# A change to a kernel

A Trainium2 kernel in raw Bass. Each change is traced through the code before it is run; then its result is given, and at the end why.

## The inputs

The reference program's inputs, by name, type and shape:

~~~text
x: float32 [2, 2048, 512]
ctx_1024: float32 [2, 77, 512]
L0_attn_Wz: float32 [4, 512, 128]
L0_attn_bz: float32 [4, 128]
L0_attn_Wh: float32 [4, 512, 128]
L0_attn_bh: float32 [4, 128]
L0_attn_Wg: float32 [512, 512]
L0_attn_bg: float32 [512]
L0_xattn_Wq: float32 [512, 512]
L0_xattn_bq: float32 [512]
L0_xattn_Wk: float32 [512, 512]
L0_xattn_bk: float32 [512]
L0_xattn_Wv: float32 [512, 512]
L0_xattn_bv: float32 [512]
L0_xattn_Wo: float32 [512, 512]
L0_xattn_bo: float32 [512]
L0_ffn_gate_W: float32 [512, 4]
L0_ffn_gate_b: float32 [4]
L0_ffn_W1: float32 [4, 512, 512]
L0_ffn_b1: float32 [4, 512]
L0_ffn_g1: float32 [4, 512]
L0_ffn_be1: float32 [4, 512]
L0_ffn_W2: float32 [4, 512, 512]
L0_ffn_b2: float32 [4, 512]
L0_ffn_g2: float32 [4, 512]
L0_ffn_be2: float32 [4, 512]
~~~

## The kernel

This version passes the check below. Parts that the changes do not touch are left out, as marked.

~~~python
from contextlib import ExitStack
import numpy as np
import concourse.bass as bass
from concourse import mybir
F32, F32R, I32 = mybir.dt.float32, mybir.dt.float32r, mybir.dt.int32
ACT = mybir.ActivationFunctionType
ALU = mybir.AluOpType
AX = mybir.AxisListType
P = 128
B, S, D = 2, 2048, 512
T = B * S
KC = D // P
CH = 512
TPC = CH // P
NCH = T // CH
NT = T // P
CPB = S // CH
NH, DH = 16, 32
HPG = P // DH
SK = 77
GK = HPG * SK
U = 3
UK = -(-GK // U)
NE = 4
EPS = 1e-5
NEG = -(2.0 ** 99)
NSLOT = 2 * T // P + NE - 1
# ... lines 28 to 36 left out
def need(engine, semaphore, value):
    if isinstance(value, int) and value <= 0:
        return
    engine.wait_ge(semaphore, value)
def need_alone(engine, semaphore, value, passed):
    need(engine, semaphore, value)
    engine.sem_inc(passed, 1)
def decoder_layer(nc, io, out, scratch_kind="Internal"):
    ctx = ExitStack()
    with ctx:
# ... lines 47 to 54 left out
        x1_d = dram("x1_rows", [T, D], F32)
        xf_d = dram("xf_rows", [T + P, D], F32)
        slots_d = dram("slot_table", [NE * REG, 2], I32)
        vb_d = dram("v_blocks", [B, 2 * KC * U, UK, P], F32)
        ws_d = dram("expert_parts", [2 * NE, P, 2, KC, D], F32)
        x_v = io["x"].rearrange("b (c j p) f -> (b c) p j f", j=TPC, p=P)
        x1_v = x1_d.rearrange("(c j p) f -> c p j f", j=TPC, p=P)
        xf_v = xf_d[0:T, :].rearrange("(n p) f -> n p f", p=P)
        out_v = out[0:T, :].rearrange("(n p) f -> n p f", p=P)
# ... lines 64 to 66 left out
        def r_at(kb, n):
            return R[:, int(kb * KB_):int(kb * KB_) + n]
        def f_at(kb, n):
            return F[:, int(kb * KB_):int(kb * KB_) + n]
        def w_at(kb):
            return r_at(kb, 2 * KC * D).rearrange("p (a k f) -> p a k f", a=2, k=KC)
# ... lines 73 to 77 left out
        w_stage = r_at(132, 2 * D).rearrange("p (a f) -> p a f", a=2)
        zeros_r = r_at(132, 4 * KB_)
        ctxT = r_at(100, 2 * KC * B * SK).rearrange("p (a k n) -> p a k n", a=2, k=KC)
        v_r = r_at(116, B * 2 * D).rearrange("p (b a f) -> p b a f", b=B, a=2)
        ring = f_at(0, 3 * TPC * D).rearrange("p (r j f) -> p r j f", r=3, j=TPC)
        xn = f_at(24, TPC * D).rearrange("p (j f) -> p j f", j=TPC)
        za = f_at(32, 2 * CH).rearrange("p (i t) -> p i t", i=2)
        zb = f_at(36, 2 * CH).rearrange("p (i t) -> p i t", i=2)
        hT = f_at(40, KC * CH).rearrange("p (m t) -> p m t", m=KC)
        gate = f_at(48, 2 * CH).rearrange("p (i t) -> p i t", i=2)
        ghT = f_at(52, KC * CH).rearrange("p (m t) -> p m t", m=KC)
        w_raw = f_at(60, 2 * D).rearrange("p (i f) -> p i f", i=2)
        raw = [f_at(24 + 8 * i, KC * D).rearrange("p (k f) -> p k f", k=KC) for i in range(5)]
        ctx_rows = f_at(8, B * D).rearrange("p (b f) -> p b f", b=B)
        v_rows = f_at(12, B * D).rearrange("p (b f) -> p b f", b=B)
        bv_rows = f_at(16, D)
        prow = f_at(20, P)[0:NROWS]
        tab0 = f_at(18, TABW * 2).bitcast(I32).rearrange("p (n w) -> p n w", w=2)
        x1T, qT, outT = (w_at(16 * i) for i in range(3))
        pT = r_at(100, 2 * U * CH).rearrange("p (a u t) -> p a u t", a=2, u=U)
        vblk = r_at(112, 2 * KC * U * P).rearrange("p (a m u f) -> p a m u f", a=2, m=KC, u=U)
        mask_r = r_at(124, CPB * GK).rearrange("p (s g) -> p s g", s=CPB)
        ident_r = r_at(130, P)
        x1n = xn
        pb = [f_at(32 + 5 * i, TPC * GK).rearrange("p (j g) -> p j g", j=TPC) for i in range(2)]
        xf = f_at(50, TPC * D).rearrange("p (j f) -> p j f", j=TPC)
        base = f_at(58, 2 * D).rearrange("p (i f) -> p i f", i=2)
        xfT = f_at(42, TPC * KC * P).rearrange("p (j k t) -> p j k t", j=TPC, k=KC)
        bo_rows = f_at(62, D)
        weights = r_at(0, 4 * NE * KC * D).rearrange("p (e w a k f) -> p e w a k f", e=NE, w=2, a=2, k=KC)
# ... lines 108 to 118 stand in the diff
        before = sb("before", [P, P], F32)
        ones = sb("ones", [P, P], F32)
        causal = sb("causal", [P, SK], F32)
        tie = sb("tie", [P, NE, NE], F32)
        region0 = sb("region0", [P, NE], F32)
        tok_i = sb("token_ints", [P, TPC], I32)
        tok = sb("tokens", [P, TPC], F32)
        half = sb("minus_half", [P, TPC], F32)
        gate_w = sb("gate_w", [P, KC, NE], F32)
        gate_b = sb("gate_b", [P, NE], F32)
        smax = sb("score_max", [P, TPC * HPG], F32)
        nmax = sb("score_shift", [P, 2, TPC * HPG], F32)
        ssum = sb("score_sum", [P, 2, TPC * HPG], F32)
        srec = sb("score_rec", [P, 2, TPC * HPG], F32)
        st3 = sb("ln3_stats", [P, TPC, 6], F32)
        mv3 = sb("ln3_mean_var", [P, TPC, 2], F32)
        ve3 = sb("ln3_var_eps", [P, TPC], F32)
        rs3 = sb("ln3_rstd", [P, TPC], F32)
        gs = sb("gate_scores", [P, TPC, NE], F32)
        gcmp = sb("gate_compare", [P, 2, TPC, NE, NE], F32)
        rank = sb("gate_rank", [P, TPC, NE], F32)
# ... lines 140 to 148 left out
        slot_ix = sb("slot_rows", [P, 2, TPC], I32)
        payload = sb("slot_payload", [P, TPC, 2, 2], I32)
        plan_e = sb("plan_experts", [P, NSLOT + 3], I32)
        plan_row = sb("plan_rows", [P, NSLOT], I32)
        plan_pair = sb("plan_pairs", [P, (NSLOT + 1) // 2], I32)
# ... lines 154 to 157 left out
        tile_int = sb("tile_ints", [P, EARLY], I32)
        total = sb("expert_totals", [P, NE], F32)
        total_i = sb("expert_total_ints", [P, NE], I32)
# ... lines 161 to 164 left out
        gix = [sb(f"gather_rows{i}", [P, 1], I32) for i in range(2)]
        six = [sb(f"scatter_rows{i}", [P, 1], I32) for i in range(2)]
# ... lines 167 to 178 left out
        mean2 = sb("ln2_mean", [P, NT], F32)
        ve2 = sb("ln2_var_eps", [P, NT], F32)
        rs2 = sb("ln2_rstd", [P, NT], F32)
# ... lines 182 to 187 left out
        g_bank = [ps[:, i, :] for i in (6, 7)]
        cx_bank, m1_bank, m2_bank = ([ps[:, i, :] for i in pair] for pair in ((2, 4), (3, 6), (1, 7)))
        ch_bank = ps[:, 5, :]
        (const_ready, prow_in, ptr_done, pcol_ready, ctx_in, wk_in, wv_in, wz_in, wh_in, wg_in, bv_in,
         w_hi, w_lo, ctxT_done, ctxT_hi, ctxT_lo, k_done, k_hi, k_lo, v_done, v_ready, v_hi, v_lo,
         zero_out, vb_out, kzero, pool_step, dve_passed, pool_passed) = sems(
            "const_ready prow_in ptr_done pcol_ready ctx_in wk_in wv_in wz_in wh_in wg_in bv_in "
            "w_hi w_lo ctxT_done ctxT_hi ctxT_lo k_done k_hi k_lo v_done v_ready v_hi v_lo "
            "zero_out vb_out kzero pool_step dve_passed pool_passed")
        (x_in, ln1_stat, ln1_aggr, ln1_eps, ln1_rstd, xn_ready, a_t_done, xnT_hi, a_t_read, z_done,
         h_done, z_ready, b_ready, a_ready, h_ready, carry_ready, hT_hi, hT_lo, g_done, gate_ready, gh_ready,
         x1_out, ln2_stat, ln2_aggr, ln2_eps, ln2_rstd, split_hi, split_lo, split_out) = sems(
            "x_in ln1_stat ln1_aggr ln1_eps ln1_rstd xn_ready a_t_done xnT_hi a_t_read z_done "
            "h_done z_ready b_ready a_ready h_ready carry_ready hT_hi hT_lo g_done gate_ready gh_ready "
            "x1_out ln2_stat ln2_aggr ln2_eps ln2_rstd split_hi split_lo split_out")
        (consts_done, tok_ready, gw_in, bo_in, x1_in, vb_in, mask_ready, x1n_ready, x1b_ready, b_t_done, x1T_hi, b_t_read,
         mm_done, mm_read, qT_hi, s_done, s_read, smax_ready, shift_ready, p_rec, p_ready, pT_hi, outT_hi,
         ln3_stat, ln3_aggr, ln3_eps, ln3_rstd, xf_ready, base_ready, gs_ready, route, route_exp,
         scattered, prefill_ready, prefill_out) = sems(
            "consts_done tok_ready gw_in bo_in x1_in vb_in mask_ready x1n_ready x1b_ready b_t_done x1T_hi b_t_read "
# ... lines 208 to 217 stand in the diff
        slots_in = [sem(f"slots_in{i}") for i in range(2)]
        gix_ready, six_ready = sems("gix_ready six_ready")
        gathered = [sem(f"gathered{i}") for i in range(2)]
        added = [sem(f"added{i}") for i in range(2)]
        split_in = [sem(f"split_in{i}") for i in range(2)]
        xf_out = [sem(f"xf_out{i}") for i in range(TPC)]
        base_out = [sem(f"base_out{i}") for i in range(2)]
        def t_group(c):
            return 0 if isinstance(c, int) and c == 0 else 8 * c - 4
        def tg_group(c):
            return 8 * (NCH - 1) + 4 if isinstance(c, int) and c == NCH - 1 else 8 * c + 8
        A_T_GROUPS = 8 * NCH
        T_ORDER = "p00 p01 p02 x0 x1 x2 x3 p10 p11 p12 xf0 xf1 p20 p21 p22 xf2 xf3 p30 p31 p32".split()
        MM_ORDER = "o0 o1 r o2 v0 o3 q0 v1 q1 q2 v2 q3 g v3".split()
        LEAD = {id(T_ORDER): "x0 x1 x2 x3".split(), id(MM_ORDER): "q0 q1 q2 q3".split()}
        TAIL = {id(T_ORDER): "xf0 xf1 xf2 xf3".split(), id(MM_ORDER): "o0 o1 r o2 o3 g t".split()}
        def groups_of(order, c):
            if isinstance(c, int) and not 0 <= c < NCH:
                return [(g, i % 2) for i, g in enumerate((LEAD if c < 0 else TAIL)[id(order)])]
            n = c if isinstance(c, int) else 2
            return [(g, i % 2) for i, g in enumerate(order) if not (
                n == 0 and (g[0] in "go" or g[:2] == "xf") or n < 2 and g == "r"
                or n == NCH - 1 and (g[0] == "q" or g in ("x0", "x1", "x2", "x3")))]
        def in_front(order, c):
            if isinstance(c, int):
# ... lines 243 to 246 left out
        def t_num(c, name):
            return in_front(T_ORDER, c) + index_in(T_ORDER, c, name)
# ... lines 249 to 252 left out
        def last_in_bank(order, c, name):
            before_c = c - 1 if isinstance(c, int) else 1 if len(groups_of(order, 1)) == len(order) else 2
            own = groups_of(order, c)
            at = index_in(order, c, name)
            older = [] if isinstance(c, int) and c < 0 else groups_of(order, before_c)
# ... lines 258 to 264 left out
        def slot3(c):
            return ring[:, (c + NCH) % 3] if isinstance(c, int) else ring[:, bass.ds((c + NCH) % 3, 1)].rearrange(
                "p r j f -> p (r j) f")
        def expert_at(engine, i):
            return engine.value_load(plan_e[0:1, bass.ds(i, 1)], min_val=0, max_val=NE - 1)
        def experts_around(engine, n):
            packed = engine.value_load(plan_pair[0:1, bass.ds(n, 1)], min_val=0, max_val=NE ** 6 - 1)
            return [packed % NE] + [packed // NE ** k % NE for k in range(1, 5)] + [packed // NE ** 5]
        def tiles_of(engine, tile):
            for i in range(4):
                around = [expert_at(engine, t) if t >= 0 else None for t in range(i - 2, i + 3)]
                tile(i // 2, i % 2, around, NSLOT - 1 - i)
            engine.wait_ge(plan_ready, 2)
            with engine.Fori(2, (NSLOT - 5) // 2) as n:
                around = experts_around(engine, n)
                for u in range(2):
                    tile(n, u, around[u:u + 5], NSLOT)
            for i in range(NSLOT - 5, NSLOT):
                if i % 2 == 0:
                    around = experts_around(engine, i // 2)
                tile(i // 2, i % 2, around[i % 2:i % 2 + 5], NSLOT - 1 - i)
# ... lines 286 to 289 left out
        def _(sp):
# ... lines 291 to 302 left out
            for slot, name, loaded in ((0, "L0_attn_Wz", wz_in), (1, "L0_attn_Wh", wh_in)):
                for n in range(KC):
                    sp.dma_start(raw[slot][:, :, n * P:(n + 1) * P],
                                 io[name][n].rearrange("(k p) f -> p k f", p=P)).then_inc(loaded, 16)
# ... lines 307 to 312 left out
            sp.dma_start(xf_d[T:T + P, :], zeros_r[:, 0:D].bitcast(F32)).then_inc(zero_out, 16)
            sp.dma_start(out[T:T + P, :], zeros_r[:, 0:D].bitcast(F32)).then_inc(zero_out, 16)
# ... lines 315 to 317 left out
            for b in range(B):
                for part in (HI, LO):
                    rows = vb_d[b, part * KC * U:(part + 1) * KC * U].rearrange("(m u) r f -> m (u r) f", m=KC)
# ... lines 321 to 340 left out
            def a_chunk(c, last=False):
                for n in range(4):
                    if n == 2 and not (isinstance(c, int) and c == 0):
                        a_store(c - 1, prefetch=not isinstance(c, int))
                    need(sp, split_lo, 4 * c + n - 1)
                    if n < 2 and isinstance(c, int) and c == 0:
# ... lines 347 to 350 left out
                    src = src[e, kc] if isinstance(c, int) else src[bass.ds(e, 1), bass.ds(kc, 1)].rearrange(
                        "a b p f -> p (a b f)")
                    sp.dma_start(w_raw[:, n % 2], src).then_inc(split_in[n % 2], 16)
                    if not (isinstance(c, int) and c == 0 and n == 0):
                        store_piece(c if n else c - 1, (n - 1) % 4, 4 * c + n)
            def store_piece(c, n, count):
# ... lines 357 to 359 left out
                dst = ws_d[e2, :, :, kc, :] if isinstance(c, int) else ws_d[
                    bass.ds(e2, 1), :, :, bass.ds(kc, 1), :].rearrange("m p a k f -> p (m a k) f")
                sp.dma_start(dst, w_stage[:, :, :].bitcast(F32)).then_inc(split_out, 16)
            def a_store(c, prefetch=True):
                need(sp, ln2_stat, 4 * (c + 1))
                x1 = ring[:, c % 3] if isinstance(c, int) else ring[:, bass.ds(c % 3, 1)].rearrange(
                    "p r j f -> p (r j) f")
                dst = x1_v[c] if isinstance(c, int) else x1_v[bass.ds(c, 1)].rearrange("c p j f -> p (c j) f")
                sp.dma_start(dst, x1).then_inc(x1_out, 16)
                sp.wait_ge(x1_out, 16 * (c + 1))
                if isinstance(c, int) and c >= NCH - 3:
                    sp.dma_start(x1, x1_v[c - (NCH - 3)]).then_inc(x1_in, 16)
                if prefetch:
                    sp.wait_ge(x_in, 16 * (c + 3))
                    src = x_v[c + 3] if isinstance(c, int) else x_v[bass.ds(c + 3, 1)].rearrange(
                        "c p j f -> p (c j) f")
                    sp.dma_start(x1, src).then_inc(x_in, 16)
            a_chunk(0)
            with sp.Fori(1, NCH - 2) as c:
                a_chunk(c)
            a_chunk(NCH - 2)
            a_chunk(NCH - 1)
            store_piece(NCH - 1, 3, 4 * NCH)
            a_store(NCH - 1, prefetch=False)
            def load_v(c):
                need(sp, mm_done, mm_num(c - 1, "v3") + 1 if not (isinstance(c, int) and c == 0) else 0)
                b = c // CPB
                src = vb_d[b] if isinstance(b, int) else vb_d[bass.ds(b, 1)].rearrange("b g r f -> (b g) r f")
                sp.dma_start(vblk[0:UK].rearrange("p a m u f -> p (a m u) f").bitcast(F32),
                             src.rearrange("g r f -> r g f")).then_inc(vb_in, 16)
            def store_rows(c):
                for j in range(TPC):
                    t = 4 * c + j
                    need(sp, xf_ready, t + 1)
                    sp.dma_start(xf_v[t] if isinstance(t, int) else xf_v[bass.ds(t, 1)].rearrange("n p f -> p (n f)"),
                                 xf[:, j]).then_inc(xf_out[j], 16)
                    need(sp, base_ready, t + 1)
                    sp.dma_start(out_v[t] if isinstance(t, int) else out_v[bass.ds(t, 1)].rearrange("n p f -> p (n f)"),
                                 base[:, j % 2]).then_inc(base_out[j % 2], 16)
            def b_chunk(c, first=False, load=True):
                load_v(c)
                if not first:
                    store_rows(c - 1)
                    if load:
                        sp.wait_ge(x1_in, 16 * (c + 2))
                        src = x1_v[c + 2] if isinstance(c, int) else x1_v[bass.ds(c + 2, 1)].rearrange(
                            "c p j f -> p (c j) f")
                        sp.dma_start(slot3(c + 2), src).then_inc(x1_in, 16)
            sp.wait_ge(w_lo, 7)
            sp.wait_ge(g_done, KC * NCH)
            sp.dma_start(bo_rows, io["L0_xattn_bo"].partition_broadcast(P)).then_inc(bo_in, 16)
            b_chunk(0, first=True)
            b_chunk(1)
            with sp.Fori(2, NCH - 2) as c:
                b_chunk(c)
            b_chunk(NCH - 2, load=False)
            load_v(NCH - 1)
            def load_expert(s):
# ... lines 418 to 426 stand in the diff
            load_expert(3)
            load_rows(b1_rows, "L0_ffn_b1")
            load_rows(g2_rows, "L0_ffn_g2")
            store_rows(NCH - 2)
            load_rows(b2_rows, "L0_ffn_b2")
            sp.wait_ge(s_done, 2 * KC * NCH)
# ... lines 433 to 450 stand in the diff
                need(sp, slots_in[u], 16 * n)
                sp.dma_start(tile_slots[:, bass.ds(i, 1), :].rearrange("p i w -> p (i w)"),
# ... lines 453 to 461 stand in the diff
            sp.wait_ge(plan_ready, 2)
            sp.wait_ge(scattered, 16 * 2 * NT)
            with sp.Fori(EARLY // 2, NSLOT // 2) as n:
                for u in range(2):
                    load_slots(n, u)
            load_slots(NSLOT // 2, 0)
        @block.tensor
        def _(pe):
            def product(dst, terms, n_k, stationary, moving):
                last = None
                for t, (a, b) in enumerate(terms):
                    for k in range(n_k):
                        last = nc.tensor.matmul(dst, stationary(a, k), moving(b, k), start=(t == 0 and k == 0),
                                                stop=(t == len(terms) - 1 and k == n_k - 1))
                return last
            pe.wait_ge(const_ready, 1)
            pe.wait_ge(prow_in, 16 * 7)
            nc.tensor.transpose(g_bank[0][:, 0:NROWS], prow[:, :], ident[0:NROWS, 0:NROWS]).then_inc(ptr_done, 1)
            pe.wait_ge(ctx_in, 16)
            for half_k in range(2):
# ... lines 482 to 576 left out
            def x1_to_features(c, at, ks):
                for k in ks:
# ... lines 579 to 584 left out
                    last.then_inc(b_t_done, 1)
            def queries(c, at, m):
                mm_free(at, f"q{m}")
                pe.wait_ge(b_t_read, t_num(c - 1, "x3") + 1)
                product(mb(at, f"q{m}"), TERMS, KC, lambda a, k: wq[:, a, k, m * P:(m + 1) * P],
                        lambda a, k: x1T[:, a, k, :]).then_inc(mm_done, 1)
            def scores(c, m, tiles):
# ... lines 592 to 595 left out
                for j in tiles:
                    for t, (a, a2) in enumerate(TERMS):
                        keys = kblk[:, a2, b, m, :] if isinstance(b, int) else kblk[:, a2, bass.ds(b, 1), m, :].rearrange(
# ... lines 599 to 601 left out
                    if j == 0:
                        s = c % CPB
                        last = nc.tensor.matmul(
                            s_banks[:, j, :], ident_r, mask_r[:, s, :] if isinstance(s, int) else
                            mask_r[:, bass.ds(s, 1), :].rearrange("p s g -> p (s g)"), start=False, stop=True)
                last.then_inc(s_done, 1)
            def probs_to_keys(c, m, parts):
                for u in parts:
# ... lines 610 to 616 left out
                    last.then_inc(b_t_done, 1)
            def attend(c, m):
                mm_free(c, f"v{m}")
                pe.wait_ge(vb_in, 16 * (c + 1))
                pe.wait_ge(pT_hi, 12 * c + U * (m + 1))
                for t, (a, a2) in enumerate(((HI, HI), (LO, HI), (HI, LO))):
                    if a2 == LO:
                        pe.wait_ge(b_t_read, t_num(c, f"p{m}{U - 1}") + 1)
                    for u in range(U):
                        n = min(UK, GK - u * UK)
                        last = nc.tensor.matmul(mb(c, f"v{m}"), vblk[0:n, a, m, u, :], pT[0:n, a2, u, :],
                                                start=(t == 0 and u == 0), stop=(t == len(TERMS) - 1 and u == U - 1))
# ... lines 629 to 637 left out
            def xf_to_features(c, at, j):
                t_free(at, f"xf{j}")
                pe.wait_ge(xf_ready, 4 * c + j + 1)
                for k in range(KC):
                    last = nc.tensor.transpose(tb(at, f"xf{j}")[:, k * P:(k + 1) * P], xf[:, j, k * P:(k + 1) * P],
                                               ident[:, :])
                last.then_inc(b_t_done, 1)
            def gate_scores(at, tiles=range(TPC)):
                if tiles[0] == 0:
                    mm_free(at, "g")
                for j in tiles:
                    pe.wait_ge(b_t_read, t_num(at, f"xf{j}") + 1)
# ... lines 650 to 654 left out
            def positions(c, at, name, totals=False):
                mm_free(at, name)
                pe.wait_ge(route, NROUTE * c + ROUTE_COUNTED)
                dst = mb(at, name)[:, 0:TPC * NE]
                nc.tensor.matmul(dst, before[:, :], sel[:, :, :].rearrange("p j e -> p (j e)"), start=True, stop=False)
                last = nc.tensor.matmul(dst, ones[:, :], counts[:, 0:TPC, :].rearrange("p j e -> p (j e)"),
# ... lines 661 to 754 left out
            def expert_product(dst, e, w, stationary, ready=None):
                for t, (a, a2) in enumerate(TERMS):
                    if a == LO and ready is not None:
                        pe.wait_ge(*ready)
                    for k in range(KC):
                        last = nc.tensor.matmul(
                            dst, stationary[:, a, k, :],
                            weights[:, bass.ds(e, 1), w, a2, k, :].rearrange("p e f -> p (e f)"),
                            start=(t == 0 and k == 0), stop=(t == len(TERMS) - 1 and k == KC - 1))
                return last
            def rows_in(n, u):
                i = 2 * n + u
                pe.wait_ge(gathered[u], 16 * (n + 1))
                need(pe, cx_lo, i - 1)
                for k in range(KC):
                    last = nc.tensor.transpose(cx_bank[u][:, k * P:(k + 1) * P], xg[u][:, k * P:(k + 1) * P], ident[:, :])
                last.then_inc(cx_done, 1)
            def first_product(i, u, e):
                pe.wait_ge(experts_ready, e + 1)
                pe.wait_ge(cx_lo, i + 1)
                need(pe, u1_ready, i - 1)
                expert_product(m1_bank[u], e, 0, xT).then_inc(m1_done, 1)
            def hidden_in(i, u):
                pe.wait_ge(n1_ready, i + 1)
                need(pe, relu_done, KC * i)
                for k in range(KC):
                    last = nc.tensor.transpose(ch_bank[:, k * P:(k + 1) * P], n1[u][:, k * P:(k + 1) * P], ident[:, :])
                last.then_inc(ch_done, 1)
# ... lines 783 to 794 left out
            pe.wait_ge(plan_ready, 1)
            pe.wait_ge(s_read, TPC * HPG * KC * NCH)
            pe.wait_ge(mm_read, mm_num(NCH, "t") + 1)
            pe.wait_ge(b_t_read, t_num(NCH, "xf3") + 1)
# ... lines 799 to 805 left out
        def _(act):
            def hi_part(dst, src):
                return nc.scalar.activation(dst, src, ACT.Copy)
# ... lines 809 to 812 left out
            for dst, src, loaded, count in ((wk, raw[3], wk_in, 16), (wv, raw[4], wv_in, 16)):
                act.wait_ge(loaded, count)
                hi_part(dst[:, HI], src).then_inc(w_hi, 1)
# ... lines 816 to 829 left out
            for dst, src, loaded, count in ((wh, raw[1], wh_in, 64), (wg, raw[2], wg_in, 16)):
                act.wait_ge(loaded, count)
                hi_part(dst[:, HI], src).then_inc(w_hi, 1)
# ... lines 833 to 866 left out
            for dst, src, loaded, used, count in ((wq, raw[3], wk_in, k_done, KC), (wo, raw[4], wv_in, v_done, B)):
                act.wait_ge(loaded, 32)
                act.wait_ge(used, count)
                hi_part(dst[:, HI], src).then_inc(w_hi, 1)
# ... lines 871 to 875 left out
            def x1_hi(c, ks):
                for k in ks:
                    act.wait_ge(b_t_done, t_num(c - 1, f"x{k}") + 1)
# ... lines 879 to 883 left out
            def exp_scores(c, m, tiles):
                for half_j in sorted({j // 2 for j in tiles if j % 2 == 0}):
                    act.wait_ge(shift_ready, 2 * (4 * c + m) + half_j + 1)
                if tiles[0] == 0:
                    need(act, p_rec, 4 * c + m - 1)
                    if m >= 2:
                        act.wait_ge(b_t_done, t_num(c, f"p{m - 2}{U - 1}") + 1)
                    elif not (isinstance(c, int) and c == 0):
                        act.wait_ge(b_t_done, t_num(c - 1, f"p{m + 2}{U - 1}") + 1)
# ... lines 893 to 898 left out
            def pT_hi_part(c, m, parts):
                for u in parts:
                    n = min(UK, GK - u * UK)
                    act.wait_ge(b_t_done, t_num(c, f"p{m}{u}") + 1)
# ... lines 903 to 976 left out
            def rows_hi(i, u):
                act.wait_ge(cx_done, i + 1)
                need(act, m1_done, i)
                hi_part(xT[:, HI].rearrange("p k t -> p (k t)"), cx_bank[u]).then_inc(cx_hi, 1)
            def hidden(i, e):
                act.wait_ge(ch_done, i + 1)
                need(act, hl_ready, i)
                for k in range(KC):
                    at = slice(k * P, (k + 1) * P)
                    nc.scalar.activation(hf[:, at], ch_bank[:, at], ACT.Relu,
                                         scale=pcol[:, bass.ds(e * KC + (ROW_G1 + k), 1)],
                                         bias=pcol[:, bass.ds(e * KC + (ROW_BE1 + k), 1)]).then_inc(relu_done, 1)
                need(act, m2_done, i)
                act.wait_ge(relu_done, KC * (i + 1))
                hi_part(hTc[:, HI].rearrange("p k t -> p (k t)"), hf).then_inc(hh_ready, 1)
            def weigh_rows(n, u):
# ... lines 993 to 995 left out
                nc.scalar.activation(y2[u], z2, ACT.Copy, scale=tile_slots[:, bass.ds(2 * n + u, 1), 1].bitcast(F32)).then_inc(y2_ready, 1)
            def c_tile(n, u, experts, after):
                i = 2 * n + u
                hidden(i, experts[2])
                if not (isinstance(i, int) and i < 2):
# ... lines 1001 to 1003 left out
            act.wait_ge(plan_ready, 1)
# ... lines 1005 to 1007 left out
            for i in (NSLOT - 2, NSLOT - 1):
                weigh_rows(i // 2, i % 2)
        @block.vector
        def _(dve):
            V = nc.vector
            def lo_part(dst, src, hi):
                return V.tensor_tensor(dst, src, hi.bitcast(F32), ALU.subtract)
# ... lines 1015 to 1024 left out
            for i, (dst, src) in enumerate(((wk, raw[3]), (wv, raw[4]))):
                dve.wait_ge(w_hi, i + 1)
                lo_part(dst[:, LO], src, dst[:, HI]).then_inc(w_lo, 1)
# ... lines 1028 to 1038 left out
            def xr(c, j):
                return ring[:, c % 3, j] if isinstance(c, int) else ring[:, bass.ds(c % 3, 1), j].rearrange(
# ... lines 1041 to 1052 left out
            def ln1_apply(c):
                dve.wait_ge(ln1_rstd, c + 1)
                need(dve, a_t_done, t_group(c - 1) + 4 if not (isinstance(c, int) and c == 0) else 0)
# ... lines 1056 to 1065 left out
            def carry_at(c, m, n):
                at = c + c // CPB + n
                return carry[:, m, at:at + 1] if isinstance(at, int) else carry[:, m, bass.ds(at, 1)]
# ... lines 1069 to 1092 left out
            def ln2_means(c):
# ... lines 1094 to 1097 left out
                t = bass.ds(4 * c, 4)
# ... lines 1099 to 1144 left out
            def w_low(n, dst, src):
                dve.wait_ge(w_hi, n)
                lo_part(dst[:, LO], src, dst[:, HI]).then_inc(w_lo, 1)
# ... lines 1148 to 1155 left out
            for i, (dst, src) in enumerate(((wq, raw[3]), (wo, raw[4]))):
                dve.wait_ge(w_hi, i + 6)
                lo_part(dst[:, LO], src, dst[:, HI]).then_inc(w_lo, 1)
# ... lines 1159 to 1168 left out
            def x1_rows_n(c):
                dve.wait_ge(x1_in, 16 * (c + 1))
                dve.wait_ge(ln2_rstd, c + 1)
                if not (isinstance(c, int) and c == 0):
                    dve.wait_ge(b_t_done, t_num(c - 2, "x3") + 1)
                for j in range(TPC):
                    t = 4 * c + j
                    V.tensor_scalar(x1n[:, j, :], slot3(c)[:, j, :], mean2[:, bass.ds(t, 1)], rs2[:, bass.ds(t, 1)],
# ... lines 1177 to 1201 left out
            def pT_lo_part(c, m, parts):
                for u in parts:
                    n = min(UK, GK - u * UK)
                    dve.wait_ge(pT_hi, 12 * c + U * m + u + 1)
# ... lines 1206 to 1209 left out
            def x2_rows(c, at, j):
                t = 4 * c + j
                dve.wait_ge(mm_done, mm_num(at, f"o{j}") + 1)
                dve.wait_ge(x1b_ready, t + 1)
# ... lines 1214 to 1216 left out
            def ln3_pair(c, i):
                need_alone(dve, ln3_stat, 4 * c + 2 * i + 2, dve_passed)
                need_alone(dve, xf_ready, 4 * (c - 1) + 2 * i + 2, dve_passed)
# ... lines 1220 to 1223 left out
            def ln3_apply(c, at, j):
                dve.wait_ge(ln3_rstd, 2 * c + j // 2 + 1)
                need(dve, xf_out[j], 16 * c)
                need(dve, base_ready, 4 * (c - 1) + j + 1)
                if not (isinstance(at, int) and at == 1):
                    dve.wait_ge(b_t_done, t_num(at - 1, f"xf{j}") + 1)
                V.tensor_scalar(xf[:, j, :], slot3(c)[:, j, :], mv3[:, j, 0:1], rs3[:, j:j + 1],
                                ALU.subtract, ALU.mult).then_inc(xf_ready, 1)
            def xf_features(c, at, j):
                dve.wait_ge(b_t_done, t_num(at, f"xf{j}") + 1)
                V.tensor_copy(xfT[:, j].rearrange("p k t -> p (k t)"), tb(at, f"xf{j}")).then_inc(b_t_read, 1)
# ... lines 1235 to 1301 left out
            class Plan:
                n = 0
                def __call__(self, instruction):
                    self.n += 1
                    instruction.then_inc(plan, 1)
                    dve.wait_ge(plan, self.n)
# ... lines 1308 to 1336 left out
            def plan_early():
# ... lines 1338 to 1343 left out
                dve.sem_inc(plan_ready, 1)
            def plan_late():
                expert_tiles(P - 1)
                plan_step(V.tensor_tensor(tiles[:, :], tiles[:, :], taken[:, :], ALU.subtract))
                plan_tiles(EARLY, NSLOT - EARLY, taken)
            def pack_plan():
                plan_step(V.memset(plan_e[:, NSLOT:], 0))
                pairs = plan_pair[:, 1:(NSLOT + 1) // 2]
                behind = NSLOT - 2
# ... lines 1353 to 1356 left out
                dve.sem_inc(plan_ready, 1)
# ... lines 1358 to 1478 left out
            def row_of(rows, e):
                return rows[:, bass.ds(e, 1), :].rearrange("p e f -> p (e f)")
            def rows_lo(i, u):
                dve.wait_ge(cx_hi, i + 1)
                lo_part(xT[:, LO].rearrange("p k t -> p (k t)"), cx_bank[u], xT[:, HI].rearrange("p k t -> p (k t)")).then_inc(
                    cx_lo, 1)
# ... lines 1485 to 1493 left out
            def hidden_rows(i, u, e):
                need(dve, n1_ready, i)
                dve.wait_ge(m1_done, i + 1)
                V.tensor_tensor(u1, m1_bank[u], row_of(b1_rows, e), ALU.add).then_inc(u1_ready, 1)
            def hidden_norm(i, u):
                dve.wait_ge(c1_rstd, i + 1)
                need(dve, ch_done, i - 1)
                V.tensor_scalar(n1[u], u1, c_mv[:, 0, 0:1], c_rs[:, 0:1], ALU.subtract, ALU.mult).then_inc(n1_ready, 1)
# ... lines 1502 to 1508 left out
            def out_norm(i, e):
# ... lines 1510 to 1512 left out
                V.scalar_tensor_tensor(z2, v2, c_rs[:, 1:2], row_of(be2_rows, e), ALU.mult,
                                       ALU.add).then_inc(z2_ready, 1)
            def c_tile(n, u, experts, after):
                i = 2 * n + u
                last = (n if u else n - 1), 1 - u
                early = i if isinstance(i, int) else 2
                if after >= 1:
                    statistics(i + 1, 0, u1, u1_ready, c1_stat)
                    moments(i + 1, 0, c1_stat, c1_aggr)
                if early >= 1:
                    out_rows(*last, experts[1])
                if after >= 1:
                    add_eps(i + 1, 0, c1_aggr, c1_eps)
                if early >= 2:
                    out_norm(i - 2, experts[0])
                if early >= 1:
                    statistics(i - 1, 1, u2[1 - u], u2_ready, c2_stat)
                if after >= 1:
                    hidden_norm(i + 1, 1 - u)
                if early >= 1:
                    moments(i - 1, 1, c2_stat, c2_aggr)
                if after >= 2:
                    hidden_rows(i + 2, u, experts[4])
                if early >= 1:
                    add_eps(i - 1, 1, c2_aggr, c2_eps)
                if after >= 3:
# ... lines 1539 to 1545 stand in the diff
            rows_lo(0, 0)
            plan_late()
            hidden_rows(0, 0, expert_at(dve, 0))
            rows_lo(1, 1)
            statistics(0, 0, u1, u1_ready, c1_stat)
            moments(0, 0, c1_stat, c1_aggr)
            add_eps(0, 0, c1_aggr, c1_eps)
            hidden_norm(0, 0)
# ... lines 1554 to 1559 stand in the diff
            out_rows(i // 2, i % 2, e)
            out_norm(i - 1, expert_at(dve, i - 1))
            statistics(i, 1, u2[i % 2], u2_ready, c2_stat)
            moments(i, 1, c2_stat, c2_aggr)
            add_eps(i, 1, c2_aggr, c2_eps)
            out_scale(i // 2, i % 2, e)
            out_norm(i, e)
        @block.gpsimd
        def _(pool):
            G = nc.gpsimd
            G.memset(half[:, :], -0.5)
            G.memset(causal[:, :], 0.0)
            G.memset(before[:, :], 1.0)
            G.memset(ones[:, :], 1.0)
            G.memset(tie[:, :, :], 0.0)
            for e in range(NE):
                G.memset(region0[:, e:e + 1], float(e * REG))
            G.iota(tok_i[:, :], pattern=[[P, TPC]], base=0, channel_multiplier=1)
            G.iota(tile_int[:, :], pattern=[[1, EARLY]], base=0, channel_multiplier=0)
            G.iota(tab0[:, :, 0], pattern=[[1, TABW]], base=0, channel_multiplier=TABW)
            G.memset(ident[:, :], 0.0).then_inc(pool_step, 1)
            pool.wait_ge(pool_step, 1)
            G.affine_select(out=ident[:, :], in_=ident[:, :], compare_op=ALU.not_equal, fill=1.0, base=0,
# ... lines 1583 to 1585 left out
            G.affine_select(out=causal[:, :], in_=causal[:, :], compare_op=ALU.is_ge, fill=NEG, base=0,
                            pattern=[[-1, SK]], channel_multiplier=1)
            G.affine_select(out=before[:, :], in_=before[:, :], compare_op=ALU.is_gt, fill=0.0, base=0,
# ... lines 1589 to 1593 left out
            def ln2_pow(c):
                t = bass.ds(4 * c, 4)
# ... lines 1596 to 1605 left out
            def add_bo(c):
                for j in range(TPC):
                    need_alone(pool, x1n_ready, 4 * c + j + 1, pool_passed)
                    G.tensor_tensor(slot3(c)[:, j, :], slot3(c)[:, j, :], bo_rows, ALU.add).then_inc(x1b_ready, 1)
            def normalise(c, m):
                pool.wait_ge(p_rec, 4 * c + m + 1)
                p3 = pb[m % 2].rearrange("p j (h s) -> p (j h) s", h=HPG)
                G.tensor_tensor(p3, p3, srec[:, m % 2, :].unsqueeze(2).to_broadcast([P, TPC * HPG, SK]),
                                ALU.mult).then_inc(p_ready, 1)
            def ln3_pow(c, i):
                pool.wait_ge(ln3_eps, 2 * c + i + 1)
                need(pool, xf_ready, 4 * (c - 1) + 2 * i + 2)
                pair = slice(2 * i, 2 * i + 2)
                G.tensor_tensor(rs3[:, pair], ve3[:, pair], half[:, 0:2], ALU.pow).then_inc(ln3_rstd, 1)
            def base_row(c, j):
                t = 4 * c + j
                need(pool, base_out[j % 2], 16 * (2 * c + j // 2))
                need_alone(pool, xf_ready, t + 1, pool_passed)
                G.tensor_tensor(base[:, j % 2, :], slot3(c)[:, j, :], xf[:, j, :], ALU.add).then_inc(base_ready, 1)
            def scatter(c, j):
                need_alone(pool, route, NROUTE * (c + 1), pool_passed)
                for k in range(2):
                    G.indirect_dma_start(slots_d, bass.IndirectOffsetOnAxis(slot_ix[:, k, j:j + 1], 0),
                                         payload[:, j, k, :], None).then_inc(scattered, 16)
            def b_turn(c, back=True, back3=True, ahead=True):
                normalise(c, 0)
                if back3:
                    scatter(c - 3, 0)
                    scatter(c - 3, 1)
# ... lines 1635 to 1637 left out
                if back3:
                    scatter(c - 3, 2)
                    scatter(c - 3, 3)
                if back:
                    ln3_pow(c - 1, 1)
                    base_row(c - 1, 0)
                    base_row(c - 1, 1)
                normalise(c, 2)
                if ahead:
                    add_bo(c + 1)
                if back:
                    base_row(c - 1, 2)
                    base_row(c - 1, 3)
                normalise(c, 3)
            pool.wait_ge(bo_in, 16)
            add_bo(0)
            pool.wait_ge(prefill_out, 16)
            b_turn(0, back=False, back3=False)
            b_turn(1, back3=False)
            b_turn(2, back3=False)
            with pool.Fori(3, NCH - 1) as c:
                b_turn(c)
            b_turn(NCH - 1, ahead=False)
            for j in range(TPC):
# ... lines 1662 to 1671 stand in the diff
                need(pool, gathered[u], 16 * n)
                need_alone(pool, slots_in[u], 16 * (n + 1), pool_passed)
                G.tensor_copy(gix[u][:, :], tile_slots[:, bass.ds(i, 1), 0]).then_inc(gix_ready, 1)
# ... lines 1675 to 1680 stand in the diff
                need_alone(pool, slots_in[u], 16 * (n + 1), pool_passed)
                G.tensor_copy(six[u][:, :], tile_slots[:, bass.ds(i, 1), 0]).then_inc(six_ready, 1)
                need(pool, added[1 - u], 16 * (n + u))
                need(pool, y2_ready, i + 1)
                need_alone(pool, six_ready, i + 1, pool_passed)
                G.indirect_dma_start(out, bass.IndirectOffsetOnAxis(six[u][:, 0:1], 0), y2[u], None,
                                     compute_op=ALU.add).then_inc(added[u], 16)
            def rstd(i, which, eps, done):
                pool.wait_ge(eps, i + 1)
                G.tensor_tensor(c_rs[:, which:which + 1], c_ve[:, which:which + 1], half[:, 0:1],
                                ALU.pow).then_inc(done, 1)
            def hidden_lo(i):
                pool.wait_ge(hh_ready, i + 1)
                G.tensor_tensor(hTc[:, LO].rearrange("p k t -> p (k t)"), hf,
                                hTc[:, HI].rearrange("p k t -> p (k t)").bitcast(F32), ALU.subtract).then_inc(hl_ready, 1)
            def c_tile(n, u, experts, after):
                i = 2 * n + u
                early = i if isinstance(i, int) else 2
                if early == 0:
                    hidden_lo(i)
                if after >= 1:
                    rstd(i + 1, 0, c1_eps, c1_rstd)
                if early:
                    hidden_lo(i)
                if early >= 2:
                    add_out(n - 1, u)
                if after >= 5:
# ... lines 1708 to 1719 stand in the diff
            scatter(NCH - 1, 1)
            gather(1, 1)
            scatter(NCH - 1, 2)
            gather(2, 0)
            scatter(NCH - 1, 3)
# ... lines 1725 to 1731 stand in the diff
            add_out((NSLOT - 1) // 2, (NSLOT - 1) % 2)
            pool.wait_ge(added[0], 16 * ((NSLOT + 1) // 2))
            pool.wait_ge(added[1], 16 * (NSLOT // 2))
def kernel(**inputs):
    import concourse.bacc as bacc
    from concourse.bass_utils import run_bass_kernel_spmd
    nc = bacc.Bacc("TRN2", target_bir_lowering=False, num_devices=1)
    arrays = {f"in_{name}": np.ascontiguousarray(array) for name, array in inputs.items()}
    io = {name: nc.dram_tensor(f"in_{name}", arrays[f"in_{name}"].shape, mybir.dt.from_np(arrays[f"in_{name}"].dtype),
                               kind="ExternalInput").ap() for name in inputs}
    out = nc.dram_tensor("out", [T + P, D], F32, kind="ExternalOutput").ap()
    decoder_layer(nc, io, out)
    result = run_bass_kernel_spmd(nc, [arrays], core_ids=[0]).results[0]["out"]
    return result[:T].reshape(B, S, D)
~~~

## The check

Each version is built for the chip and then run in the instruction-level simulator with its race detector on. The run must end, and the outputs must be finite and agree with the reference within bounds. A version can fail by a data race, a semaphore race, a deadlock, NaN or inf, wrong values, a read of memory that it has not written, or a refusal by the build. The simulator fills memory that was never written with NaN and refuses most reads of bytes that still belong to an earlier tile. The race detector takes semaphore waits and drains, with what follows from them, as order. Queue order serves between TensorE's matmuls and transposes, except in the row-tile case below; on another engine it does not order a compute instruction's write after an earlier compute instruction's read, whatever the distance. It also counts as data races, when nothing orders them, two engines on one PSUM bank and 32-partition quadrant, reads included; two matmuls from different row tiles of one tiling mode into one bank and quadrant; and two Pool instructions in which different Q7 cores both read or both write the same 16 partitions, the cores being counted from each operand's start partition. A wait on an engine's compute instruction covers its earlier compute instructions. Most reads of SBUF or PSUM bytes last written under another tensor's name are refused, padding included.

## Change 1, to the kernel above

~~~diff
--- before.py
+++ after.py
@@ -108,11 +108,11 @@
         xT = r_at(128, 2 * KC * P).rearrange("p (a k t) -> p a k t", a=2, k=KC)
         hTc = r_at(132, 2 * KC * P).rearrange("p (a k t) -> p a k t", a=2, k=KC)
         b1_rows, b2_rows, g2_rows, be2_rows = (f_at(kb, NE * D).rearrange("p (e f) -> p e f", e=NE)
-                                               for kb in (8, 16, 24, 32))
-        tile_slots = f_at(0, 2 * NSLOT).bitcast(I32).rearrange("p (i w) -> p i w", w=2)
+                                               for kb in (8, 16, 24, 0))
+        tile_slots = f_at(32, 2 * NSLOT).bitcast(I32).rearrange("p (i w) -> p i w", w=2)
         xg = [f_at(kb, D) for kb in (62, 40)]
         u1, hf, v2, z2 = (f_at(kb, D) for kb in (42, 46, 50, 52))
-        n1 = [f_at(kb, D) for kb in (2, 44)]
+        n1 = [f_at(kb, D) for kb in (34, 44)]
         u2 = [f_at(kb, D) for kb in (48, 58)]
         y2 = [f_at(kb, D) for kb in (54, 56)]
         ident = sb("ident", [P, P], F32)
@@ -208,10 +208,10 @@
             "mm_done mm_read qT_hi s_done s_read smax_ready shift_ready p_rec p_ready pT_hi outT_hi "
             "ln3_stat ln3_aggr ln3_eps ln3_rstd xf_ready base_ready gs_ready route route_exp "
             "scattered prefill_ready prefill_out")
-        (p1_in, plan, plan_ready, experts_ready, cx_done, cx_hi, cx_lo, m1_done, u1_ready, ch_done, relu_done,
+        (moe_rows_in, be2_in, plan, plan_ready, experts_ready, cx_done, cx_hi, cx_lo, m1_done, u1_ready, ch_done, relu_done,
          hh_ready, hl_ready, m2_done, u2_ready, c1_stat, c1_aggr, c1_eps, c1_rstd, n1_ready, c2_stat, c2_aggr, c2_eps,
          c2_rstd, v2_ready, z2_ready, y2_ready) = sems(
-            "p1_in plan plan_ready experts_ready cx_done cx_hi cx_lo m1_done u1_ready ch_done relu_done "
+            "moe_rows_in be2_in plan plan_ready experts_ready cx_done cx_hi cx_lo m1_done u1_ready ch_done relu_done "
             "hh_ready hl_ready m2_done u2_ready c1_stat c1_aggr c1_eps c1_rstd n1_ready c2_stat c2_aggr c2_eps "
             "c2_rstd v2_ready z2_ready y2_ready")
         w_in = [sem(f"w_in{i}") for i in range(2 * NE)]
@@ -418,9 +418,9 @@
                 e, w = s // 2, s % 2
                 sp.dma_start(weights[:, e, w].rearrange("p a k f -> p (a k f)").bitcast(F32),
                              ws_d[s].rearrange("p a k f -> p (a k f)")).then_inc(w_in[s], 16)
-            def load_rows(dst, name):
+            def load_rows(dst, name, loaded=moe_rows_in):
                 sp.dma_start(dst, io[name].rearrange("e f -> (e f)").partition_broadcast(P).rearrange(
-                    "p (e f) -> p e f", e=NE)).then_inc(p1_in, 16)
+                    "p (e f) -> p e f", e=NE)).then_inc(loaded, 16)
             sp.wait_ge(split_out, 16 * 4 * NCH)
             sp.wait_ge(mm_done, mm_num(NCH - 2, "q3") + 1)
             load_expert(0)
@@ -433,18 +433,12 @@
             load_expert(1)
             load_expert(5)
             sp.wait_ge(b_t_done, t_num(NCH - 1, f"p3{U - 1}") + 1)
-            load_rows(be2_rows, "L0_ffn_be2")
             sp.wait_ge(mm_done, mm_num(NCH - 1, "v3") + 1)
             load_expert(6)
             load_expert(7)
             sp.wait_ge(mm_done, mm_num(NCH, "o3") + 1)
             load_expert(2)
             load_expert(4)
-            store_rows(NCH - 1)
-            for e in range(NE):
-                sp.wait_ge(w_in[2 * e], 16)
-                sp.wait_ge(w_in[2 * e + 1], 16)
-                sp.sem_inc(experts_ready, 1)
             def load_slots(n, u):
                 i = 2 * n + u
                 row = sp.value_load(plan_row[0:1, bass.ds(i, 1)], min_val=0, max_val=NE * REG - P)
@@ -453,9 +447,14 @@
                              slots_d[bass.ds(row, P), :]).then_inc(slots_in[u], 16)
             sp.wait_ge(plan_ready, 1)
             sp.wait_ge(scattered, 16 * 2 * TPC * EARLY_CH)
-            sp.wait_ge(base_ready, NT)
             for u in range(2):
                 load_slots(0, u)
+            store_rows(NCH - 1)
+            load_rows(be2_rows, "L0_ffn_be2", be2_in)
+            for e in range(NE):
+                sp.wait_ge(w_in[2 * e], 16)
+                sp.wait_ge(w_in[2 * e + 1], 16)
+                sp.sem_inc(experts_ready, 1)
             with sp.Fori(1, EARLY // 2) as n:
                 for u in range(2):
                     load_slots(n, u)
@@ -1539,7 +1538,7 @@
                     rows_lo(i + 3, 1 - u)
                 if early >= 1:
                     out_scale(*last, experts[1])
-            dve.wait_ge(p1_in, 16 * 4)
+            dve.wait_ge(moe_rows_in, 16 * 3)
             for j in range(TPC):
                 dve.wait_ge(xf_out[j], 16 * NCH)
             dve.wait_ge(base_ready, NT)
@@ -1554,6 +1553,7 @@
             pack_plan()
             hidden_rows(1, 1, expert_at(dve, 1))
             rows_lo(2, 0)
+            dve.wait_ge(be2_in, 16)
             tiles_of(dve, c_tile)
             i = NSLOT - 1
             e = expert_at(dve, i)
@@ -1662,10 +1662,6 @@
                 scatter(NCH - 3, j)
             for i in range(2):
                 ln3_pow(NCH - 1, i)
-            for j in range(TPC):
-                scatter(NCH - 2, j)
-            for j in range(TPC):
-                base_row(NCH - 1, j)
             def gather(n, u):
                 i = 2 * n + u
                 need(pool, cx_done, i - 1)
@@ -1675,6 +1671,16 @@
                 need_alone(pool, gix_ready, i + 1, pool_passed)
                 G.indirect_dma_start(xg[u], None, xf_d, bass.IndirectOffsetOnAxis(gix[u][:, 0:1], 0)).then_inc(
                     gathered[u], 16)
+            pool.wait_ge(b_t_done, t_num(NCH - 1, f"p3{U - 1}") + 1)
+            pool.wait_ge(x1b_ready, NT)
+            for j in range(TPC):
+                scatter(NCH - 2, j)
+            for j in range(TPC):
+                pool.wait_ge(xf_out[j], 16 * NCH)
+            gather(0, 0)
+            gather(0, 1)
+            for j in range(TPC):
+                base_row(NCH - 1, j)
             def add_out(n, u):
                 i = 2 * n + u
                 need(pool, added[u], 16 * n)
@@ -1708,12 +1714,6 @@
                     gather(n + 2 + u, 1 - u)
                 if early >= 1:
                     rstd(i - 1, 1, c2_eps, c2_rstd)
-            pool.wait_ge(b_t_done, t_num(NCH - 1, f"p3{U - 1}") + 1)
-            pool.wait_ge(x1b_ready, NT)
-            for j in range(TPC):
-                pool.wait_ge(xf_out[j], 16 * NCH)
-            gather(0, 0)
-            gather(0, 1)
             scatter(NCH - 1, 0)
             rstd(0, 0, c1_eps, c1_rstd)
             gather(1, 0)
@@ -1725,7 +1725,6 @@
             for i in range(2):
                 pool.wait_ge(base_out[i], 16 * NT // 2)
             pool.wait_ge(zero_out, 160)
-            pool.wait_ge(p1_in, 16 * 4)
             tiles_of(pool, c_tile)
             add_out((NSLOT - 2) // 2, (NSLOT - 2) % 2)
             rstd(NSLOT - 1, 1, c2_eps, c2_rstd)
~~~

### Trace

1. Hunks in order.
   - Hunk 1 moves `be2_rows` from 32 to 0 KiB of F, `tile_slots` from 0 to 32 and `n1[0]` from 2 to 34.
   - Hunk 2 replaces semaphore `p1_in` by `moe_rows_in` and `be2_in`.
   - Hunk 3 gives `load_rows` a semaphore argument.
   - Hunk 4 (SP) takes the be2 load, `store_rows(NCH - 1)` and the `experts_ready` loop out of their old place.
   - Hunk 5 (SP) drops `sp.wait_ge(base_ready, NT)` and puts those three after `load_slots(0, u)`.
   - Hunks 6 and 7 (DVE) wait `moe_rows_in` 48, and later `be2_in` 16.
   - Hunks 8 to 10 (Pool) put `scatter(NCH - 2, j)`, the four `xf_out` waits, `gather(0, 0)` and `gather(0, 1)` ahead of `base_row(NCH - 1, j)`.
   - Hunk 11 (Pool) drops the `p1_in` wait before `tiles_of`.

2. Constants: T = 4096, NCH = 8, TPC = 4, NT = 32, NSLOT = 64 + 3 = 67. `slot3(7)` is ring[(7+8)%3] = ring[0], F 0..8 KiB. `pb[0]` takes 4·308·4 = 4928 bytes from 32 KiB, and `pb[1]` the same from 37 KiB.

3. Hunk 1, `be2_rows` at 0..8 KiB: does the load overwrite chunk 7's rows while they are still read? `ln3_apply(7, ...)` and `base_row(7, j)` read ring[0]. The load is issued after `store_rows(NCH - 1)`, whose last pass does `need(sp, base_ready, t + 1)` with t = 31, so 32. All 32 base rows are then done, and each waited for its `xf_ready`. That order holds on paper, provided SP gets past `store_rows(7)`.

4. `tile_slots` at 32 KiB, 67·2·4 = 536 bytes, lies on `pb[0]`. Does anything still read the probabilities? SP has already done `sp.wait_ge(b_t_done, t_num(NCH - 1, f"p3{U - 1}") + 1)`, which stays in hunk 4's context. That covers the PE transposes of every m, which come after `normalise`. Dropping the `base_ready` wait on this path therefore costs nothing for these bytes, since `tile_slots` no longer lies on ring[0].

5. `n1[0]` at 34..36 KiB also lies on `pb[0]`. DVE writes it first in `hidden_norm(0, 0)`, after `dve.wait_ge(c1_rstd, i + 1)`. Pool's `rstd(0, 0, ...)` gives that increment, and it stands after Pool's own wait on `p3{U - 1}`. The order is transitive, so losing be2 from the old `p1_in` count opens no race here.

6. Hunks 2, 3, 6 and 7: counts. Three loads use the default semaphore (b1, g2, b2), so 48 = `16 * 3`. One uses `be2_in`, so 16. The first printed reader of `be2_rows` is `out_norm`, called from `c_tile` for early >= 2, after `dve.wait_ge(be2_in, 16)`. Only DVE reads these rows in the printed lines; the dropped Pool wait guarded no Pool operand that is shown.

7. Gather buffers: `xg[0]` at 62 KiB lies on `bo_rows`, read by `add_bo`; `pool.wait_ge(x1b_ready, NT)` precedes the gather. `xg[1]` at 40..42 lies on the tail of `pb[1]`; the p3 wait precedes it as well. The bytes are free at the new place.

8. Now the issue order of hunks 5 and 9 together. Does anything Pool waits for before `base_row(NCH - 1, j)` depend on those base rows? Pool's lines are:
   `for j in range(TPC): pool.wait_ge(xf_out[j], 16 * NCH)`, then the two gathers, then `base_row(NCH - 1, j)`.
   Each `xf_out[j]` receives 16 per chunk from `store_rows`. Chunks 0 to 6 give 7·16 = 112. The threshold is 128, so every j needs its chunk 7 store.

9. `store_rows(7)` on SP, by hand. At j = 0, t = 28: `need(sp, xf_ready, 29)`, the store of `xf[:, 0]` brings `xf_out[0]` to 128, then `need(sp, base_ready, t + 1)` waits for 29. Only after that come base's store and the pass j = 1, which alone brings `xf_out[1]` to 128.

10. Who raises `base_ready` to 29? The only printed increment is in `base_row`. `b_turn(c)` calls `base_row(c - 1, 0..3)`, so `b_turn(7)` ends with chunk 6: 4·7 = 28. The 29th is `base_row(7, 0)`, in the loop that now follows the `xf_out` waits and the gathers.

11. The cycle at j = 1:
    - Pool passes `xf_out[0]` >= 128 and stops at `xf_out[1]` >= 128, which stands at 112.
    - SP stops at `base_ready` >= 29, which stands at 28.
    - SP would issue the `xf_out[1]` store only past that wait; Pool would issue the base row only past its own.

    Could another queue break it? All `xf_out` increments printed are SP's in `store_rows`, and all `base_ready` increments are Pool's. Engine streams run in program order through their waits, so neither can step over. In the old order `base_row(NCH - 1, j)` stood ahead of the `xf_out` waits, so SP's interleaved store-and-wait pattern could finish.

12. Could SP stop still earlier, at `load_slots(0, u)`? It needs `plan_ready` 1 and `scattered` of 16·2·TPC·EARLY_CH. EARLY_CH and the place of the `plan_early` call are in lines left out. If SP did stop there, the store of chunk 7 would not even start and Pool would stop at `xf_out[0]`. Either case ends the same way. DVE's `dve.wait_ge(xf_out[j], 16 * NCH)` and `dve.wait_ge(base_ready, NT)` then wait as well, and PE cannot pass `gathered[0]`.

13. Remaining place: the `experts_ready` loop now stands after `store_rows(7)`. It would only delay `first_product`, and it adds nothing beyond the block above.

14. Weighing. The moved overlays and the split semaphore are ordered by the lines quoted in steps 3 to 7, and no race is seen ahead of the stall. The crossed waits of steps 8 to 11 hold on every schedule, because both thresholds need the other queue's next instruction. The forecast is a hang: Pool on `xf_out[1]` >= 128 against SP on `base_ready` >= 29.

Verdict before the run: it deadlocks (chance of passing: 2 in 100).

### Result

The version deadlocked.

~~~text
DeadlockException: Deadlock detected!
simulate(): machine quiescent with 14 timeline(s) still parked — deadlock:
  Core 0: SP waits for PL, PL waits for SP.
  The program has branches, so an instruction said to be still to come may never run.
  Core 0: SP is stuck at I-501 (DMACopy, kernel.py:397): base_ready (Sem186) is 28 and must be >= 29. PL I-10840 (TensorTensor, kernel.py:1624) would add 1, but comes 12 instructions after I-10821, where PL is stuck; 3 more instructions would add to it.
  Core 0: PL is stuck at I-10821 (EventSemaphore, just before kernel.py:1670): xf_out1 (Sem240) is 112 and must be >= 128. SP I-503 (DMACopy, kernel.py:394) would add 16, but comes 1 instruction after I-501, where SP is stuck.
  Core 0: DVE is stuck at I-9285 (EventSemaphore, just before kernel.py:1013): xf_out1 (Sem240) is 112 and must be >= 128. SP I-503 (DMACopy, kernel.py:394) would add 16, but comes 1 instruction after I-501, where SP is stuck.
  Core 0: ACT is stuck at I-5967 (Activation, kernel.py:807): cx_done (Sem198) is 0 and must be >
~~~

## Trying a fix

Step 11 of the trace found this: SP's base_ready at 28, needing 29, and PL's xf_out1 at 112, needing 128, are its crossed waits. The last chunk's four xf stores must precede every base_ready wait, so that the gathers can stay ahead of base_row.

~~~diff
--- before.py
+++ after.py
@@ -450,5 +450,12 @@
             for u in range(2):
                 load_slots(0, u)
-            store_rows(NCH - 1)
+            for j in range(TPC):
+                t = 4 * (NCH - 1) + j
+                sp.wait_ge(xf_ready, t + 1)
+                sp.dma_start(xf_v[t], xf[:, j]).then_inc(xf_out[j], 16)
+            for j in range(TPC):
+                t = 4 * (NCH - 1) + j
+                sp.wait_ge(base_ready, t + 1)
+                sp.dma_start(out_v[t], base[:, j % 2]).then_inc(base_out[j % 2], 16)
             load_rows(be2_rows, "L0_ffn_be2", be2_in)
             for e in range(NE):
~~~

The four xf stores now wait only for xf_ready 29 to 32, which need no base row of chunk 7, so every xf_out reaches 128. Base stores keep their order: base_row(7, 2) needs base_out[0] at 240, given by the first one. The be2 load still follows base_ready 32. Semaphore totals and space are unchanged. The remaining risk is a race in the moved overlays or early gathers that the hang hid. Chance of passing: 87 in 100.

The patched version passed the check.

The run confirms that the four xf stores of the last chunk, issued ahead of its base stores, end the deadlock; the patched version was not run on a chip. The patch cures the fault and keeps every line of the change's Pool order. It gives up the alternation of the last chunk's xf and base stores. By the printed waits, moving `base_row(NCH - 1, j)` back ahead of the `xf_out` waits would also break the cycle, but it would give up the earlier gathers; it was not run.

## Why change 1 failed

Two queues that wait for each other's increments can both go on only if at least one of them issues its increment ahead of its own wait. The rule comes from the code and the message.

Before the change, Pool's `base_row(NCH - 1, j)` stood ahead of its `xf_out` waits, so SP's interleaving could finish.

A chip would hang too: the hang-debugging page of the Trainium skill counts an unsatisfiable set of semaphore waits among the causes of hangs. A chip run was not run.

The trace in hindsight. The forecast was right, and steps 8 to 11 decided it. Step 14's clause that both thresholds need the other queue's next instruction is false: the message puts Pool's increment 12 instructions after its stop, behind the remaining `xf_out` waits and the two gathers. The cycle needs only that each increment comes after its own queue's stop.

Step 12 left open whether SP stops earlier, at `load_slots(0, u)`, because EARLY_CH and the `plan_early` call are left out. The result settles that: SP got past it to the `base_ready` wait. Step 12's expectation that DVE waits as well is confirmed by DVE's stop at `xf_out1`.

Steps 3 to 7, on the moved buffers and the split semaphore, named no second fault. The patched version keeps those changes and passes the check.

To carry over. When waits on another queue's stores are moved ahead of the work those stores alternate with, walk both queues one loop pass at a time. Compare the increment each waits for with what the other issues only after its own wait.
